# A change to a kernel

A Trainium2 kernel in raw Bass. Each change is traced through the code before it is run; then its result is given, and at the end why.

## The inputs

From the reference program:

~~~python
kernel_name = 'mk_flamingo_gated_d1_seqx_r8_0289f3'
~~~

The reference program's inputs, by name, type and shape:

~~~text
x: float32 [32, 64, 512]
ctx_4096: float32 [32, 64, 512]
fside_Bx32xSxS2_0: float32 [32, 32, 64, 64]
mask_BxSxS2_bk0: bool [32, 64, 64]
g_xattn: float32 [1]
g_ffn: float32 [1]
L0_xattn_Wq: float32 [512, 4096]
L0_xattn_Wk: float32 [512, 4096]
L0_xattn_Wv: float32 [512, 4096]
L0_xattn_Wo: float32 [4096, 512]
L0_ffn_weight: float32 [512, 512]
L0_ffn_bias: float32 [512]
L0_ffn_lora_A: float32 [3, 16, 512]
L0_ffn_lora_B: float32 [3, 512, 16]
L0_ffn_lora_start_indices: int32 [4]
~~~

## The kernel

This version passes the check below. Parts that the changes do not touch are left out, as marked.

~~~python
from contextlib import ExitStack
import numpy as np
import concourse.bass as bass
from concourse import mybir
F32 = mybir.dt.float32
F32R = mybir.dt.float32r
I32 = mybir.dt.int32
U8 = mybir.dt.uint8
ALU = mybir.AluOpType
ACT = mybir.ActivationFunctionType
X = mybir.AxisListType.X
P = 128
NB = 32
S = 64
D = 512
H = 32
DH = 128
NL = 3
R = 16
C = D // P
HALVES = 2
T = NB * S // HALVES
TILES = T // P
BLK = 512
BLOCKS = T // BLK
PB = BLK // P
HG = 2
G = H // HG
STAGES = BLOCKS * HG
SCALE = float(DH) ** -0.5
EPS = 1e-5
MASKED = -1e30
CTX_PIECES = BLOCKS * C
LOADED = CTX_PIECES + C
PIECES = LOADED + 2
STAGE_BUFS = 4
def flamingo_block(nc, x, ctxt, pair_bias, mask, wq, wk, wv, wo, g_xattn, g_ffn, wf, fbias, lora_a, lora_b,
                   lora_starts, lora_const, out):
    with ExitStack() as ctx:
        def sb(name, shape, dt=F32):
            return ctx.enter_context(nc.sbuf_tensor(name, shape, dt))
        def pb(name):
            return ctx.enter_context(nc.psum_tensor(name, [P, 512], F32))
        def sem(name):
            return ctx.enter_context(nc.semaphore(name))
        xt = [sb(f"xt_{p}", [P, C, T], F32R) for p in ("hi", "lo")]
        ct = [sb(f"ct_{p}", [P, C, T], F32R) for p in ("hi", "lo")]
        acc = sb("acc", [P, TILES, D])
        raw_q, raw_k, raw_v = (sb(f"raw_{m}", [P, C, HG * DH]) for m in "qkv")
        raw_o = sb("raw_o", [P, HG, D])
        q_w, k_w, v_w = ([sb(f"w{m}_{p}", [P, C, HG * DH], F32R) for p in ("hi", "lo")] for m in "qkv")
        o_w = [sb(f"wo_{p}", [P, HG, D], F32R) for p in ("hi", "lo")]
        qt = [sb(f"qt_{p}", [P, BLK], F32R) for p in ("hi", "lo")]
        kt = [sb(f"kt_{p}", [P, BLK], F32R) for p in ("hi", "lo")]
        v = [[sb(f"v{b}_{p}", [P, PB, HG * DH], F32R) for p in ("hi", "lo")] for b in range(2)]
        ot = [sb(f"ot_{p}", [P, HG, BLK], F32R) for p in ("hi", "lo")]
        pt = [sb(f"pt_{p}", [P, PB, P], F32R) for p in ("hi", "lo")]
        raw_bias = [sb(f"raw_bias{b}", [P, HG, PB, S]) for b in range(BLOCKS)]
        bias_m = [sb(f"bias_m{b}", [P, PB, S]) for b in range(2)]
        score = sb("score", [P, PB, S])
        shifted = sb("shifted", [P, PB, S])
        expd = sb("expd", [P, PB, S])
        prob = sb("prob", [P, PB, P])
        row_max = sb("row_max", [P, PB])
        row_sum = sb("row_sum", [P, PB])
        row_inv = sb("row_inv", [P, PB])
        row_scale = sb("row_scale", [P, PB])
        mask_u8 = sb("mask_u8", [P, TILES, S], U8)
# ... lines 69 to 72 left out
        stage = [sb(f"stage{i}", [P, 512]) for i in range(STAGE_BUFS)]
        xn = [sb(f"xn{i}", [P, D]) for i in range(2)]
        stats = sb("stats", [P, TILES, 6])
        mean_var = sb("mean_var", [P, TILES, 2])
        std = sb("std", [P, TILES])
        rstd = sb("rstd", [P, TILES])
# ... lines 79 to 89 left out
        seg_j = sb("seg_j", [P, NB])
        use = sb("use", [P, NB])
        f_w = [c[:, :, 0:512] for c in ct]
        a_w = [c[:, :, 512:640] for c in ct]
        b_w = [c[:, :, 640:768] for c in ct]
        lo_t = ot
        q_bank, k_bank, s_bank, t_bank, pv_bank = (pb(f"{m}_bank") for m in ("q", "k", "s", "t", "pv"))
        vo_bank = [pb(f"vo_bank{i}") for i in range(3)]
        ln_bank = [vo_bank[2], pv_bank]
        y_bank = [q_bank, k_bank]
        l_bank = [s_bank, t_bank]
        raw_q_in, raw_k_in, raw_v_in, raw_o_in = (sem(f"raw_{m}_in") for m in "qkvo")
        bias_in = [sem(f"bias_in{b}") for b in range(BLOCKS)]
        x_in = [sem(f"x_in{i}") for i in range(TILES)]
        stage_in = [sem(f"stage_in{i}") for i in range(STAGE_BUFS)]
        mask_in, gate_in, fb_in, starts_in, const_in = (
            sem(f"{m}_in") for m in ("mask", "gate", "fb", "starts", "const"))
        stored = [sem(f"stored{i}") for i in range(2)]
        q_ps, k_ps, v_ps, s_ps, t_ps, pv_ps, o_ps, xt_ps, lora_ps, y_ps = (
            sem(f"{m}_ps") for m in ("q", "k", "v", "s", "t", "pv", "o", "xt", "lora", "y"))
        q_hi, k_hi, v_hi, pt_hi, ot_hi, xt_hi, stage_hi, lora_hi, wq_hi, wk_hi, wv_hi, wo_hi = (
            sem(f"{m}_hi") for m in ("q", "k", "v", "pt", "ot", "xt", "stage", "lora", "wq", "wk", "wv", "wo"))
        q_lo, k_lo, v_lo, pt_lo, ot_lo, xt_lo, stage_lo, lora_lo, wq_lo, wk_lo, wv_lo, wo_lo = (
            sem(f"{m}_lo") for m in ("q", "k", "v", "pt", "ot", "xt", "stage", "lora", "wq", "wk", "wv", "wo"))
        gate_done, exp_done, std_done = sem("gate_done"), sem("exp_done"), sem("std_done")
        score_done, max_done, shift_done, sum_done, inv_done, rscale_done, prob_done = (
            sem(f"{m}_done") for m in ("score", "max", "shift", "sum", "inv", "rscale", "prob"))
        acc_done, stats_done, aggr_done, rstd_done, xn_done, u_done, y_done = (
            sem(f"{m}_done") for m in ("acc", "stats", "aggr", "rstd", "xn", "u", "y"))
        ident_done, zero_done, seg_done, mask_done, kept_done, eps_done, fb_done = (
            sem(f"{m}_done") for m in ("ident", "zero", "seg", "mask", "kept", "eps", "fb"))
        bias_done, yb_done = sem("bias_done"), sem("yb_done")
        lora_a_in, lora_b_in, g1_in = sem("lora_a_in"), sem("lora_b_in"), sem("g1_in")
        def mm3(pe, to, left, right, first, last):
            pe.matmul(to, left[0], right[0], start=first, stop=False)
            pe.matmul(to, left[0], right[1], start=False, stop=False)
            return pe.matmul(to, left[1], right[0], start=False, stop=last)
        def parts(pair, *at):
            return [p[at] for p in pair]
        def cols(i, n):
            return slice(i * n, (i + 1) * n)
        def by(bank, n):
            return bank[:, :].rearrange("p (a b) -> p a b", a=n)
        def f32(part):
            return part.bitcast(F32)
        block = ctx.enter_context(nc.Block())
        @block.sync
        def _(sp):
            def load(to, src, at, done):
                sp.dma_start(to, src[bass.ds(at, 1)].rearrange("a p f -> (a p) f")).then_inc(done, 16)
            def flat(t):
                return t[:, :, :].rearrange("p a b -> p (a b)")
            def flat4(t):
                return t[:, :, :, :].rearrange("p a b c -> p (a b c)")
            def x_and_context(half, b):
                for j in range(C * b, C * b + C):
                    load(acc[:, j, :], x, TILES * half + j, x_in[j])
                    sp.wait_ge(stage_lo, PIECES * half + max(j - STAGE_BUFS + 1, 0))
                    load(stage[j % STAGE_BUFS][:, :], ctxt, CTX_PIECES * half + j, stage_in[j % STAGE_BUFS])
            def next_group(gg, group, bias_at):
                sp.wait_ge(wq_hi, 2 * gg + 2)
                sp.wait_ge(wq_lo, 2 * gg + 2)
                load(flat(raw_q), wq, group, raw_q_in)
                sp.wait_ge(wk_hi, 2 * gg + 2)
                sp.wait_ge(wk_lo, 2 * gg + 2)
                load(flat(raw_k), wk, group, raw_k_in)
                sp.wait_ge(wv_hi, 2 * gg + 2)
                sp.wait_ge(wv_lo, 2 * gg + 2)
                load(flat(raw_v), wv, group, raw_v_in)
                sp.wait_ge(bias_done, STAGES * gg + 2)
                load(flat4(raw_bias[0]), pair_bias, bias_at, bias_in[0])
                sp.wait_ge(wo_hi, 2 * gg + 2)
                sp.wait_ge(wo_lo, 2 * gg + 2)
                load(flat(raw_o), wo, group, raw_o_in)
                sp.wait_ge(bias_done, STAGES * gg + 4)
                load(flat4(raw_bias[1]), pair_bias, bias_at + 1, bias_in[1])
            sp.dma_start(g_in[:, 0:1], g_xattn.to_broadcast([P, 1])).then_inc(gate_in, 16)
# ... lines 167 to 169 left out
            with sp.Fori(0, HALVES) as half:
                sp.wait_ge(y_done, TILES * half)
                sp.wait_ge(kept_done, half)
                sp.wait_ge(mask_done, half)
# ... lines 174 to 182 left out
                for i in range(TILES):
                    sp.wait_ge(y_done, TILES * half + i + 1)
                    sp.dma_start(out[bass.ds(TILES * half + i, 1)].rearrange("a p f -> (a p) f"),
                                 y_out[i % 2][:, :]).then_inc(stored[i % 2], 16)
# ... lines 187 to 189 left out
        def _(pe):
            def v_tiles(t, u, grp, tb):
                bank = vo_bank[u]
                pe.wait_ge(wv_lo, 2 * grp + 2)
                for i in range(2):
                    tile = PB * tb + 2 * u + i
                    for c in range(C):
                        mm = mm3(pe, bank[:, cols(i, 256)], parts(ct, slice(None), c, cols(tile, P)),
                                 parts(v_w, slice(None), c, slice(None)), c == 0, c == C - 1)
                mm.then_inc(v_ps, 1)
            def out_tile(p):
                bank = vo_bank[(2 + p) % 3]
                for h in range(HG):
                    mm = mm3(pe, bank[:, :], parts(ot, slice(None), h, cols(p, P)),
                             parts(o_w, slice(None), h, slice(None)), h == 0, h == HG - 1)
                mm.then_inc(o_ps, 1)
            def slot(gg, s, now=True, before=True, first=False, out_before=True):
                n, t, grp = STAGES * gg + s, BLOCKS * gg + s // 2, gg + s // STAGES
                h, tb = s % HG, s // 2 % BLOCKS
                if now:
                    tokens = cols(tb, BLK)
                    for w, w_lo, src, bank, lo, done in ((q_w, wq_lo, xt, q_bank, q_lo, q_ps),
                                                         (k_w, wk_lo, ct, k_bank, k_lo, k_ps)):
                        pe.wait_ge(w_lo, 2 * grp + 1 + h)
                        pe.wait_ge(lo, n)
                        for c in range(C):
                            mm = mm3(pe, bank[:, :], parts(w, slice(None), c, cols(h, DH)),
                                     parts(src, slice(None), c, tokens), c == 0, c == C - 1)
                        mm.then_inc(done, 1)
                def block_product(u):
                    if s % 2 == 0 and now:
                        if u == 0 and not first:
                            pe.wait_ge(acc_done, PB * (t - 1))
                        v_tiles(t, u, grp, tb)
                    if s % 2 == 1 and out_before:
                        if u == 0:
                            pe.wait_ge(ot_lo, n - 1)
                            pe.wait_ge(wo_lo, 2 * (gg + (s // 2 - 1) // 2) + 2)
                            pe.wait_ge(acc_done, PB * (t - 1))
                        for p in (2 * u, 2 * u + 1):
                            if p in (1, 2) and now:
                                pe.wait_ge(v_lo, 2 * t + p)
                            if p == 3:
                                pe.wait_ge(acc_done, PB * (t - 1) + 1)
                            out_tile(p)
                block_product(0)
                if before:
                    pe.wait_ge(prob_done, n)
                    pe.wait_ge(pt_lo, n - 1)
                    for p in range(PB):
                        mm = pe.transpose(t_bank[:, cols(p, P)], prob[:, p, :], ident[:, :])
                    mm.then_inc(t_ps, 1)
                block_product(1)
                if now:
                    pe.wait_ge(q_lo, n + 1)
                    pe.wait_ge(k_lo, n + 1)
                    pe.wait_ge(score_done, n)
                    for p in range(PB):
                        mm = mm3(pe, s_bank[:, cols(p, P)], parts(qt, slice(None), cols(p, P)),
                                 parts(kt, slice(None), cols(p, P)), True, True)
                    mm.then_inc(s_ps, 1)
                if before:
                    vb, vh = v[(s - 1) // 2 % 2], (s - 1) % HG
                    pe.wait_ge(v_lo, 2 * (BLOCKS * gg + (s - 1) // 2) + 2)
                    pe.wait_ge(pt_lo, n)
                    pe.wait_ge(ot_lo, n - 1)
                    for p in range(PB):
                        mm = mm3(pe, pv_bank[:, cols(p, P)], parts(vb, slice(None), p, cols(vh, DH)),
                                 parts(pt, slice(None), p, slice(None)), True, True)
                    mm.then_inc(pv_ps, 1)
            def transposes(run, i):
                pe.wait_ge(xn_done, TILES * run + i + 1)
                pe.wait_ge(xt_lo, TILES * run + max(i - 1, 0))
                for c in range(C):
                    mm = pe.transpose(ln_bank[i % 2][:, cols(c, P)], xn[i % 2][:, cols(c, P)], ident[:, :])
                mm.then_inc(xt_ps, 1)
            def lora_inner(half, b):
                pe.wait_ge(xt_lo, TILES * (2 * half + 1) + PB * (b + 1))
                for c in range(C):
                    mm = mm3(pe, l_bank[b][:, :], parts(a_w, slice(None), c, slice(None)),
                             parts(xt, slice(None), c, cols(b, BLK)), c == 0, c == C - 1)
                mm.then_inc(lora_ps, 1)
            def dense(half, i):
                pe.wait_ge(y_done, TILES * half + max(i - 1, 0))
                pe.wait_ge(lora_lo, BLOCKS * half + i // PB + 1)
                for c in range(C):
                    mm3(pe, y_bank[i % 2][:, :], parts(xt, slice(None), c, cols(i, P)),
                        parts(f_w, slice(None), c, slice(None)), c == 0, False)
                mm3(pe, y_bank[i % 2][:, :], parts(lo_t, slice(None), i // PB, cols(i % PB, P)), b_w,
                    False, True).then_inc(y_ps, 1)
            pe.wait_ge(ident_done, 2)
            with pe.Fori(0, HALVES) as half:
# ... lines 282 to 310 left out
        def _(act):
            def hi(to, src, done, func=ACT.Copy, **kw):
                act.activation(to, src, func, **kw).then_inc(done, 1)
            def weights_qk(grp, h):
                for raw, arrived, to, ps, done in ((raw_q, raw_q_in, q_w, q_ps, wq_hi),
                                                   (raw_k, raw_k_in, k_w, k_ps, wk_hi)):
                    act.wait_ge(arrived, 16 * (grp + 1))
                    if h == 1:
                        act.wait_ge(ps, STAGES * grp)
                    hi(to[0][:, :, cols(h, DH)], raw[:, :, cols(h, DH)], done)
            def weights_v(grp):
                act.wait_ge(raw_v_in, 16 * (grp + 1))
                for u in range(2):
                    hi(v_w[0][:, cols(u, 2), :], raw_v[:, cols(u, 2), :], wv_hi)
            def weights_o(grp):
                act.wait_ge(raw_o_in, 16 * (grp + 1))
                act.wait_ge(o_ps, BLOCKS * PB * grp)
                for u in range(HG):
                    hi(o_w[0][:, u, :], raw_o[:, u, :], wo_hi, scale=gate[:, 0:1])
            def slot(gg, s, now=True, before=True, first=False):
                n, t, grp = STAGES * gg + s, BLOCKS * gg + s // 2, gg + s // STAGES
                tb = s // 2 % BLOCKS
                if now:
                    act.wait_ge(s_ps, n)
                    act.wait_ge(q_ps, n + 1)
                    hi(qt[0][:, :], q_bank[:, :], q_hi)
                    act.wait_ge(k_ps, n + 1)
                    hi(kt[0][:, :], k_bank[:, :], k_hi)
                    if s % STAGES == 0:
                        weights_qk(grp, 1)
                    if s % STAGES == 2:
                        weights_qk(grp + 1, 0)
                        weights_o(grp)
                    if s % STAGES == 3:
                        weights_v(grp + 1)
                if now and s % 2 == 0:
                    if not first:
                        act.wait_ge(pv_ps, 2 * (t - 1))
                    act.wait_ge(v_ps, 2 * t + 1)
                    hi(v[tb][0][:, 0:2, :], by(vo_bank[0], 2), v_hi)
                if before:
                    act.wait_ge(pv_ps, n - 1)
                    act.wait_ge(t_ps, n)
                    hi(pt[0][:, :, :], by(t_bank, PB), pt_hi)
                if now and s % 2 == 0:
                    act.wait_ge(v_ps, 2 * t + 2)
                    hi(v[tb][0][:, 2:4, :], by(vo_bank[1], 2), v_hi)
                if before:
                    act.wait_ge(o_ps, PB * (BLOCKS * gg + (s - 1) // 2))
                    act.wait_ge(pv_ps, n)
                    hi(ot[0][:, (s - 1) % HG, :], pv_bank[:, :], ot_hi)
                if now:
                    act.wait_ge(sum_done, n)
                    act.wait_ge(prob_done, n)
                    act.wait_ge(shift_done, n + 1)
                    hi(expd[:, :, :], shifted[:, :, :], exp_done, ACT.Exp)
            def deviations(run, b):
                act.wait_ge(aggr_done, TILES * run + PB * (b + 1))
                act.activation(std[:, cols(b, PB)], mean_var[:, cols(b, PB), 1], ACT.Sqrt,
                               bias=eps[:, 0:1]).then_inc(std_done, 1)
            def turned(run, i):
                act.wait_ge(xt_ps, TILES * run + i + 1)
                hi(xt[0][:, :, cols(i, P)], by(ln_bank[i % 2], C), xt_hi)
            def stage_loaded(half, j):
                act.wait_ge(stage_in[j % STAGE_BUFS], 16 * (LOADED // STAGE_BUFS * half + j // STAGE_BUFS + 1))
            def context_piece(half, j):
                stage_loaded(half, j)
                hi(ct[0][:, j % C, cols(j // C, BLK)], stage[j % STAGE_BUFS][:, :], stage_hi)
# ... lines 379 to 381 left out
            act.wait_ge(eps_done, 1)
            act.dma_start(raw_v[:, :, :].rearrange("p a b -> p (a b)"), wv[0]).then_inc(raw_v_in, 16)
            act.dma_start(raw_bias[0][:, :, :, :].rearrange("p a b c -> p (a b c)"), pair_bias[0]).then_inc(bias_in[0], 16)
            act.dma_start(raw_o[:, :, :].rearrange("p a b -> p (a b)"), wo[0]).then_inc(raw_o_in, 16)
            act.dma_start(raw_bias[1][:, :, :, :].rearrange("p a b c -> p (a b c)"), pair_bias[1]).then_inc(bias_in[1], 16)
            act.dma_start(starts_i[:, :], lora_starts.to_broadcast([P, NL + 1])).then_inc(starts_in, 16)
# ... lines 388 to 395 left out
            with act.Fori(0, HALVES) as half:
# ... lines 397 to 414 left out
                act.wait_ge(v_ps, 2 * BLOCKS * G * (half + 1))
                act.wait_ge(k_ps, STAGES * G * (half + 1))
                for j in range(CTX_PIECES, LOADED):
                    stage_loaded(half, j)
# ... lines 419 to 423 left out
                slot(G * half + (G - 1), 4, now=False)
                act.wait_ge(q_ps, STAGES * G * (half + 1))
                for b in range(BLOCKS):
                    deviations(2 * half + 1, b)
                for b in range(BLOCKS):
                    for i in range(PB * b, PB * b + PB):
                        turned(2 * half + 1, i)
                    if b == 0:
                        act.wait_ge(o_ps, PB * BLOCKS * G * (half + 1))
                        act.wait_ge(u_done, BLOCKS * half + 1)
                        hi(lo_t[0][:, 0, :], lora_u[:, :], lora_hi)
                act.wait_ge(u_done, BLOCKS * half + 2)
                hi(lo_t[0][:, 1, :], lora_u[:, :], lora_hi)
        @block.vector
        def _(dve):
            def lo(to, src, of, done):
                dve.tensor_tensor(to, src, f32(of), ALU.subtract).then_inc(done, 1)
            def lo_scaled(to, src, scale, of, done):
                dve.scalar_tensor_tensor(out=to, in0=src, scalar=scale, in1=f32(of), op0=ALU.mult,
                                         op1=ALU.subtract).then_inc(done, 1)
            def slot(gg, s, now=True, before=True, out_before=True):
                n, t, grp = STAGES * gg + s, BLOCKS * gg + s // 2, gg + s // STAGES
                tb = s // 2 % BLOCKS
                if now:
                    dve.wait_ge(q_hi, n + 1)
                    lo(qt[1][:, :], q_bank[:, :], qt[0][:, :], q_lo)
                    dve.wait_ge(k_hi, n + 1)
                    lo(kt[1][:, :], k_bank[:, :], kt[0][:, :], k_lo)
                    if s % STAGES == 2:
                        for u in range(HG):
                            dve.wait_ge(wo_hi, 2 * grp + 1 + u)
                            lo_scaled(o_w[1][:, u, :], raw_o[:, u, :], gate[:, 0:1], o_w[0][:, u, :], wo_lo)
                def block_product(u):
                    if now and s % 2 == 0:
                        dve.wait_ge(v_hi, 2 * t + 1 + u)
                        lo(v[tb][1][:, cols(u, 2), :], by(vo_bank[u], 2), v[tb][0][:, cols(u, 2), :], v_lo)
                    if out_before and s % 2 == 1:
                        if u == 0:
                            dve.wait_ge(acc_done, PB * (t - 1))
                        for p in (2 * u, 2 * u + 1):
                            dve.wait_ge(o_ps, PB * (t - 1) + p + 1)
                            tile = PB * ((s // 2 - 1) % BLOCKS) + p
                            dve.tensor_tensor(acc[:, tile, :], vo_bank[(2 + p) % 3][:, :], acc[:, tile, :],
                                              ALU.add).then_inc(acc_done, 1)
                block_product(0)
                if before:
                    dve.wait_ge(pt_hi, n)
                    lo(pt[1][:, :, :], by(t_bank, PB), pt[0][:, :, :], pt_lo)
                block_product(1)
                if now:
                    dve.wait_ge(bias_done, n + 1)
                    dve.wait_ge(shift_done, n)
                    dve.wait_ge(s_ps, n + 1)
                    for b in range(2):
                        rows = cols(b, S)
                        mm = dve.scalar_tensor_tensor(out=score[rows, :, :], in0=by(s_bank, PB)[rows, :, rows],
                                                      scalar=SCALE, in1=bias_m[s % 2][rows, :, :],
                                                      op0=ALU.mult, op1=ALU.add)
                    mm.then_inc(score_done, 1)
                    dve.wait_ge(score_done, n + 1)
                    dve.tensor_reduce(row_max[:, :], score[:, :, :], X, ALU.max).then_inc(max_done, 1)
                if before:
                    dve.wait_ge(ot_hi, n)
                    lo(ot[1][:, (s - 1) % HG, :], pv_bank[:, :], ot[0][:, (s - 1) % HG, :], ot_lo)
                if now:
                    dve.wait_ge(exp_done, n + 1)
                    dve.tensor_reduce(row_sum[:, :], expd[:, :, :], X, ALU.add).then_inc(sum_done, 1)
                    dve.wait_ge(sum_done, n + 1)
                    dve.reciprocal(row_inv[:, :], row_sum[:, :]).then_inc(inv_done, 1)
                    dve.wait_ge(inv_done, n + 1)
                    dve.tensor_tensor(row_scale[:, :], row_inv[:, :], row_kept[:, cols(tb, PB)],
                                      ALU.mult).then_inc(rscale_done, 1)
            def statistics(run, b):
                for i in range(PB * b, PB * b + PB):
                    dve.bn_stats(stats[:, i, :], acc[:, i, :]).then_inc(stats_done, 1)
                all_four = TILES * run + PB * (b + 1)
                dve.lower_val(all_four)
                dve.wait_ge(seg_done, 1)
                dve.wait_ge(stats_done, all_four)
                for i in range(PB * b, PB * b + PB):
                    dve.bn_aggr(mean_var[:, i, :], stats[:, i, :]).then_inc(aggr_done, 1)
            def invert(run, b):
                dve.wait_ge(std_done, BLOCKS * run + b + 1)
                dve.reciprocal(rstd[:, cols(b, PB)], std[:, cols(b, PB)]).then_inc(rstd_done, 1)
                dve.wait_ge(rstd_done, BLOCKS * run + b + 1)
            def normalise(run, i):
                dve.wait_ge(xt_ps, TILES * run + max(i - 1, 0))
                dve.tensor_scalar(xn[i % 2][:, :], acc[:, i, :], mean_var[:, i, 0:1], rstd[:, i:i + 1],
                                  ALU.subtract, ALU.mult).then_inc(xn_done, 1)
            def turned(run, i):
                dve.wait_ge(xt_hi, TILES * run + i + 1)
                lo(xt[1][:, :, cols(i, P)], by(ln_bank[i % 2], C), xt[0][:, :, cols(i, P)], xt_lo)
            def norm_tiles(run, b):
                for i in range(PB * b, PB * b + PB):
                    normalise(run, i)
                    if i > PB * b:
                        turned(run, i - 1)
                turned(run, PB * b + PB - 1)
            def lora_use(half, b):
                dve.wait_ge(lora_ps, BLOCKS * half + b + 1)
                dve.wait_ge(seg_done, 2 * NL + 3)
                batches = use[:, bass.ds(2 * TILES * half + 2 * PB * b, 2 * PB)]
                dve.tensor_tensor(lora_u[:, :].rearrange("p (b s) -> p b s", b=2 * PB), by(l_bank[b], 2 * PB),
                                  batches.unsqueeze(2).to_broadcast([P, 2 * PB, S]), ALU.mult).then_inc(u_done, 1)
                dve.wait_ge(lora_hi, BLOCKS * half + b + 1)
                lo(lo_t[1][:, b, :], lora_u[:, :], lo_t[0][:, b, :], lora_lo)
            def context_piece(half, j):
                dve.wait_ge(stage_hi, PIECES * half + j + 1)
                at = (slice(None), j % C, cols(j // C, BLK))
                lo(ct[1][at], stage[j % STAGE_BUFS][:, :], ct[0][at], stage_lo)
            dve.memset(eps[:, :], EPS).then_inc(eps_done, 1)
            dve.memset(prob[:, :, :], 0.0).then_inc(zero_done, 1)
            dve.memset(raw_a[:, :, :], 0.0).then_inc(zero_done, 1)
            dve.memset(raw_b[:, :], 0.0).then_inc(zero_done, 1)
            dve.wait_ge(gate_done, 1)
            dve.wait_ge(fb_in, 16)
            dve.tensor_scalar(fb[:, :], fb[:, :], gate[:, 1:2], None, ALU.mult).then_inc(fb_done, 1)
            dve.wait_ge(starts_in, 16)
            dve.wait_ge(const_in, 16)
            dve.tensor_copy(starts_f[:, :], starts_i[:, :]).then_inc(seg_done, 1)
            dve.wait_ge(seg_done, 1)
            dve.tensor_scalar(seg[:, :], lconst[:, 0:NB], starts_f[:, 0:1], None, ALU.is_ge).then_inc(seg_done, 1)
            for j in range(1, NL + 1):
                dve.wait_ge(seg_done, 2 * j)
                dve.tensor_scalar(seg_j[:, :], lconst[:, 0:NB], starts_f[:, j:j + 1], None, ALU.is_ge).then_inc(seg_done, 1)
                dve.wait_ge(seg_done, 2 * j + 1)
                dve.tensor_tensor(seg[:, :], seg[:, :], seg_j[:, :], ALU.add).then_inc(seg_done, 1)
            dve.wait_ge(seg_done, 2 * NL + 2)
            dve.tensor_scalar(use[:, :], seg[:, :], lconst[:, NB:NB + 1], None, ALU.is_equal).then_inc(seg_done, 1)
            with dve.Fori(0, HALVES) as half:
# ... lines 554 to 563 left out
                dve.wait_ge(mask_in, 16 * (half + 1))
                dve.tensor_reduce(row_kept[:, :], mask_u8[:, :, :], X, ALU.max).then_inc(kept_done, 1)
                dve.wait_ge(kept_done, half + 1)
                slot(G * half, 0, before=False)
# ... lines 568 to 577 left out
                for j in range(CTX_PIECES, LOADED):
                    dve.wait_ge(stage_hi, PIECES * half + j + 1)
                    c = j - CTX_PIECES
                    lo_scaled(f_w[1][:, c, :], stage[j % STAGE_BUFS][:, :], gate[:, 1:2], f_w[0][:, c, :], stage_lo)
                dve.wait_ge(stage_hi, PIECES * half + LOADED + 1)
                lo(a_w[1], raw_a[:, :, :], a_w[0], stage_lo)
                dve.wait_ge(stage_hi, PIECES * half + LOADED + 2)
                lo_scaled(b_w[1], raw_b[:, :].rearrange("p (a b) -> p a b", a=C), gate[:, 1:2], b_w[0], stage_lo)
                slot(G * half + (G - 1), 4, now=False)
                slot(G * half + (G - 1), 5, now=False, before=False)
                run = 2 * half + 1
                dve.wait_ge(acc_done, PB * BLOCKS * G * (half + 1))
                for b in range(BLOCKS):
                    statistics(run, b)
# ... lines 592 to 598 left out
                for i in range(TILES):
# ... lines 600 to 604 left out
                    dve.tensor_tensor(y_out[i % 2][:, :], y_bank[i % 2][:, :], acc[:, i, :],
                                      ALU.add).then_inc(y_done, 1)
        @block.gpsimd
        def _(pool):
            def lo(to, src, of, done):
                pool.tensor_tensor(to, src, f32(of), ALU.subtract).then_inc(done, 1)
            def weights_qk(grp, h):
                for raw, w, w_hi, w_lo in ((raw_q, q_w, wq_hi, wq_lo), (raw_k, k_w, wk_hi, wk_lo)):
                    pool.wait_ge(w_hi, 2 * grp + 1 + h)
                    at = (slice(None), slice(None), cols(h, DH))
                    lo(w[1][at], raw[at], w[0][at], w_lo)
            def weights_v(grp):
                for u in range(2):
                    pool.wait_ge(wv_hi, 2 * grp + 1 + u)
                    lo(v_w[1][:, cols(u, 2), :], raw_v[:, cols(u, 2), :], v_w[0][:, cols(u, 2), :], wv_lo)
            def slot(gg, s, first=False):
                n, grp = STAGES * gg + s, gg + s // STAGES
                tb = s // 2 % BLOCKS
                pool.wait_ge(prob_done, n)
                pool.wait_ge(bias_in[tb], 16 * (grp + 1))
                if not first:
                    pool.wait_ge(score_done, n - 1)
                pool.tensor_tensor(bias_m[s % 2][:, :, :], raw_bias[tb][:, s % HG, :, :],
                                   mask_add[:, cols(tb, PB), :], ALU.add).then_inc(bias_done, 1)
                if s % STAGES == 0:
                    weights_qk(grp, 1)
                if s % STAGES == 2:
                    weights_qk(grp + 1, 0)
                if s % STAGES == 3:
                    weights_v(grp + 1)
                pool.wait_ge(exp_done, n)
                pool.wait_ge(max_done, n + 1)
                pool.tensor_tensor(shifted[:, :, :], score[:, :, :],
                                   row_max[:, :].unsqueeze(2).to_broadcast([P, PB, S]),
                                   ALU.subtract).then_inc(shift_done, 1)
                pool.wait_ge(t_ps, n)
                pool.wait_ge(rscale_done, n + 1)
                for b in range(2):
                    rows = cols(b, S)
                    last = pool.tensor_tensor(prob[rows, :, rows], expd[rows, :, :],
                                              row_scale[rows, :].unsqueeze(2).to_broadcast([S, PB, S]), ALU.mult)
                last.then_inc(prob_done, 1)
            pool.memset(ident[:, :], 0.0).then_inc(ident_done, 1)
            pool.wait_ge(ident_done, 1)
            pool.affine_select(out=ident[:, :], in_=ident[:, :], compare_op=ALU.not_equal, fill=1.0, base=0,
                               pattern=[[-1, P]], channel_multiplier=1).then_inc(ident_done, 1)
            weights_qk(0, 0)
            weights_v(0)
            with pool.Fori(0, HALVES) as half:
                mask_loads = 16 * (half + 1)
                pool.lower_val(mask_loads)
                pool.wait_ge(zero_done, 1)
                pool.wait_ge(mask_in, mask_loads)
                pool.tensor_scalar(mask_add[:, :, :], mask_u8[:, :, :], -1.0, -MASKED, ALU.add,
                                   ALU.mult).then_inc(mask_done, 1)
                pool.wait_ge(mask_done, half + 1)
                slot(G * half, 0, first=True)
                slot(G * half, 1)
                with pool.Fori(0, G - 1) as g:
                    for s in range(2, STAGES + 2):
                        slot(G * half + g, s)
                slot(G * half + (G - 1), 2)
                slot(G * half + (G - 1), 3)
                pool.wait_ge(fb_done, 1)
                for i in range(TILES):
                    pool.wait_ge(xn_done, TILES * (2 * half + 1) + i + 1)
                    pool.tensor_tensor(acc[:, i, :], acc[:, i, :], fb[:, :], ALU.add).then_inc(yb_done, 1)
_OUTS = [((NB, S, D), "float32")]
def kernel(**inputs):
    import numpy as _np
# ... lines 675 to 678 left out
    def by_group(w):
        return w.reshape(C, P, G, HG * DH).transpose(2, 1, 0, 3).reshape(G, P, C * HG * DH)
    bias = a["fside_Bx32xSxS2_0"].reshape(HALVES, BLOCKS, PB, 2, G, HG, S, S)
    mask = a["mask_BxSxS2_bk0"].reshape(HALVES, TILES, 2, S, S)
    arrays = {
# ... lines 684 to 698 left out
        "lora_const": _np.concatenate([_np.tile(_np.arange(NB, dtype=_np.float32), (P, 1)),
# ... lines 700 to 703 left out
    args = [nc.dram_tensor(k, v.shape, _mybir.dt.from_np(v.dtype), kind="ExternalInput").ap()
            for k, v in arrays.items()]
    args.append(nc.dram_tensor("out_0", (HALVES * TILES, P, D), _mybir.dt.float32, kind="ExternalOutput").ap())
# ... lines 707 to 710 left out
~~~

## The check

Each version is built for the chip and then run in the instruction-level simulator with its race detector on. The run must end, and the outputs must be finite and agree with the reference within bounds. A version can fail by a data race, a semaphore race, a deadlock, NaN or inf, wrong values, a read of memory that it has not written, or a refusal by the build. The simulator fills memory that was never written with NaN and refuses most reads of bytes that still belong to an earlier tile.

## Change 1, to the kernel above

~~~diff
--- before.py
+++ after.py
@@ -51,14 +51,16 @@
         q_w, k_w, v_w = ([sb(f"w{m}_{p}", [P, C, HG * DH], F32R) for p in ("hi", "lo")] for m in "qkv")
         o_w = [sb(f"wo_{p}", [P, HG, D], F32R) for p in ("hi", "lo")]
         qt = [sb(f"qt_{p}", [P, BLK], F32R) for p in ("hi", "lo")]
-        kt = [sb(f"kt_{p}", [P, BLK], F32R) for p in ("hi", "lo")]
+        kt = sb("kt", [P, PB, 2, P], F32R)
         v = [[sb(f"v{b}_{p}", [P, PB, HG * DH], F32R) for p in ("hi", "lo")] for b in range(2)]
         ot = [sb(f"ot_{p}", [P, HG, BLK], F32R) for p in ("hi", "lo")]
-        pt = [sb(f"pt_{p}", [P, PB, P], F32R) for p in ("hi", "lo")]
+        pt = sb("pt", [P, PB, 2, P], F32R)
         raw_bias = [sb(f"raw_bias{b}", [P, HG, PB, S]) for b in range(BLOCKS)]
         bias_m = [sb(f"bias_m{b}", [P, PB, S]) for b in range(2)]
         score = sb("score", [P, PB, S])
         shifted = sb("shifted", [P, PB, S])
+        score_b = sb("score_b", [P, PB, S])
+        attn = sb("attn", [P, BLK])
         expd = sb("expd", [P, PB, S])
         prob = sb("prob", [P, PB, P])
         row_max = sb("row_max", [P, PB])
@@ -93,11 +95,16 @@
         a_w = [c[:, :, 512:640] for c in ct]
         b_w = [c[:, :, 640:768] for c in ct]
         lo_t = ot
-        q_bank, k_bank, s_bank, t_bank, pv_bank = (pb(f"{m}_bank") for m in ("q", "k", "s", "t", "pv"))
-        vo_bank = [pb(f"vo_bank{i}") for i in range(3)]
-        ln_bank = [vo_bank[2], pv_bank]
+        q_bank, k_bank = pb("q_bank"), pb("k_bank")
+        vo_bank = [pb(f"vo_bank{i}") for i in range(2)]
+        s_two = ctx.enter_context(nc.psum_tensor("s_two", [P, PB, 2, P], F32))
+        pv_two = ctx.enter_context(nc.psum_tensor("pv_two", [P, PB, 2, P], F32))
+        s_half, pv_half = ([two[:, 2 * i:2 * i + 2, :, :].rearrange("p a b c -> p (a b c)") for i in range(2)]
+                           for two in (s_two, pv_two))
+        t_bank = pv_half[0]
+        ln_bank = pv_half
         y_bank = [q_bank, k_bank]
-        l_bank = [s_bank, t_bank]
+        l_bank = s_half
         raw_q_in, raw_k_in, raw_v_in, raw_o_in = (sem(f"raw_{m}_in") for m in "qkvo")
         bias_in = [sem(f"bias_in{b}") for b in range(BLOCKS)]
         x_in = [sem(f"x_in{i}") for i in range(TILES)]
@@ -107,15 +114,15 @@
         stored = [sem(f"stored{i}") for i in range(2)]
         q_ps, k_ps, v_ps, s_ps, t_ps, pv_ps, o_ps, xt_ps, lora_ps, y_ps = (
             sem(f"{m}_ps") for m in ("q", "k", "v", "s", "t", "pv", "o", "xt", "lora", "y"))
-        q_hi, k_hi, v_hi, pt_hi, ot_hi, xt_hi, stage_hi, lora_hi, wq_hi, wk_hi, wv_hi, wo_hi = (
-            sem(f"{m}_hi") for m in ("q", "k", "v", "pt", "ot", "xt", "stage", "lora", "wq", "wk", "wv", "wo"))
+        q_hi, k_hi, v_hi, pt_hi, ot_b, ot_hi, xt_hi, stage_hi, lora_hi, wq_hi, wk_hi, wv_hi, wo_hi = (
+            sem(f"{m}_hi") for m in ("q", "k", "v", "pt", "ot_b", "ot", "xt", "stage", "lora", "wq", "wk", "wv", "wo"))
         q_lo, k_lo, v_lo, pt_lo, ot_lo, xt_lo, stage_lo, lora_lo, wq_lo, wk_lo, wv_lo, wo_lo = (
             sem(f"{m}_lo") for m in ("q", "k", "v", "pt", "ot", "xt", "stage", "lora", "wq", "wk", "wv", "wo"))
         gate_done, exp_done, std_done = sem("gate_done"), sem("exp_done"), sem("std_done")
-        score_done, max_done, shift_done, sum_done, inv_done, rscale_done, prob_done = (
-            sem(f"{m}_done") for m in ("score", "max", "shift", "sum", "inv", "rscale", "prob"))
-        acc_done, stats_done, aggr_done, rstd_done, xn_done, u_done, y_done = (
-            sem(f"{m}_done") for m in ("acc", "stats", "aggr", "rstd", "xn", "u", "y"))
+        score_b_done, score_done, max_done, shift_done, sum_done, inv_done, rscale_done, prob_done = (
+            sem(f"{m}_done") for m in ("score_b", "score", "max", "shift", "sum", "inv", "rscale", "prob"))
+        ot_sum, acc_done, stats_done, aggr_done, rstd_done, xn_done, u_done, y_done = (
+            sem(f"{m}_done") for m in ("ot_sum", "acc", "stats", "aggr", "rstd", "xn", "u", "y"))
         ident_done, zero_done, seg_done, mask_done, kept_done, eps_done, fb_done = (
             sem(f"{m}_done") for m in ("ident", "zero", "seg", "mask", "kept", "eps", "fb"))
         bias_done, yb_done = sem("bias_done"), sem("yb_done")
@@ -130,6 +137,9 @@
             return slice(i * n, (i + 1) * n)
         def by(bank, n):
             return bank[:, :].rearrange("p (a b) -> p a b", a=n)
+        def both(pe, to, left, right):
+            pe.matmul(to, left[0], right, start=True, stop=False)
+            return pe.matmul(to, left[1], right, start=False, stop=True)
         def f32(part):
             return part.bitcast(F32)
         block = ctx.enter_context(nc.Block())
@@ -198,7 +208,7 @@
                                  parts(v_w, slice(None), c, slice(None)), c == 0, c == C - 1)
                 mm.then_inc(v_ps, 1)
             def out_tile(p):
-                bank = vo_bank[(2 + p) % 3]
+                bank = vo_bank[p % 2]
                 for h in range(HG):
                     mm = mm3(pe, bank[:, :], parts(ot, slice(None), h, cols(p, P)),
                              parts(o_w, slice(None), h, slice(None)), h == 0, h == HG - 1)
@@ -225,17 +235,16 @@
                         if u == 0:
                             pe.wait_ge(ot_lo, n - 1)
                             pe.wait_ge(wo_lo, 2 * (gg + (s // 2 - 1) // 2) + 2)
-                            pe.wait_ge(acc_done, PB * (t - 1))
                         for p in (2 * u, 2 * u + 1):
-                            if p in (1, 2) and now:
-                                pe.wait_ge(v_lo, 2 * t + p)
-                            if p == 3:
-                                pe.wait_ge(acc_done, PB * (t - 1) + 1)
+                            if p < 2 and now:
+                                pe.wait_ge(v_lo, 2 * t + p + 1)
+                            if p >= 2 or not now:
+                                pe.wait_ge(acc_done, PB * (t - 1) + p - 1)
                             out_tile(p)
                 block_product(0)
                 if before:
                     pe.wait_ge(prob_done, n)
-                    pe.wait_ge(pt_lo, n - 1)
+                    pe.wait_ge(ot_sum, n - 1)
                     for p in range(PB):
                         mm = pe.transpose(t_bank[:, cols(p, P)], prob[:, p, :], ident[:, :])
                     mm.then_inc(t_ps, 1)
@@ -245,17 +254,14 @@
                     pe.wait_ge(k_lo, n + 1)
                     pe.wait_ge(score_done, n)
                     for p in range(PB):
-                        mm = mm3(pe, s_bank[:, cols(p, P)], parts(qt, slice(None), cols(p, P)),
-                                 parts(kt, slice(None), cols(p, P)), True, True)
+                        mm = both(pe, s_two[:, p, :, :], parts(qt, slice(None), cols(p, P)), kt[:, p, :, :])
                     mm.then_inc(s_ps, 1)
                 if before:
                     vb, vh = v[(s - 1) // 2 % 2], (s - 1) % HG
                     pe.wait_ge(v_lo, 2 * (BLOCKS * gg + (s - 1) // 2) + 2)
                     pe.wait_ge(pt_lo, n)
-                    pe.wait_ge(ot_lo, n - 1)
                     for p in range(PB):
-                        mm = mm3(pe, pv_bank[:, cols(p, P)], parts(vb, slice(None), p, cols(vh, DH)),
-                                 parts(pt, slice(None), p, slice(None)), True, True)
+                        mm = both(pe, pv_two[:, p, :, :], parts(vb, slice(None), p, cols(vh, DH)), pt[:, p, :, :])
                     mm.then_inc(pv_ps, 1)
             def transposes(run, i):
                 pe.wait_ge(xn_done, TILES * run + i + 1)
@@ -335,7 +341,7 @@
                     act.wait_ge(q_ps, n + 1)
                     hi(qt[0][:, :], q_bank[:, :], q_hi)
                     act.wait_ge(k_ps, n + 1)
-                    hi(kt[0][:, :], k_bank[:, :], k_hi)
+                    hi(kt[:, :, 0, :], by(k_bank, PB), k_hi)
                     if s % STAGES == 0:
                         weights_qk(grp, 1)
                     if s % STAGES == 2:
@@ -351,14 +357,17 @@
                 if before:
                     act.wait_ge(pv_ps, n - 1)
                     act.wait_ge(t_ps, n)
-                    hi(pt[0][:, :, :], by(t_bank, PB), pt_hi)
+                    hi(pt[:, :, 0, :], by(t_bank, PB), pt_hi)
                 if now and s % 2 == 0:
                     act.wait_ge(v_ps, 2 * t + 2)
                     hi(v[tb][0][:, 2:4, :], by(vo_bank[1], 2), v_hi)
                 if before:
+                    act.wait_ge(ot_lo, n - 1)
+                    act.wait_ge(pv_ps, n)
+                    act.activation(by(attn, PB), pv_two[:, :, 1, :], ACT.Copy).then_inc(ot_b, 1)
                     act.wait_ge(o_ps, PB * (BLOCKS * gg + (s - 1) // 2))
-                    act.wait_ge(pv_ps, n)
-                    hi(ot[0][:, (s - 1) % HG, :], pv_bank[:, :], ot_hi)
+                    act.wait_ge(ot_sum, n)
+                    hi(ot[0][:, (s - 1) % HG, :], attn[:, :], ot_hi)
                 if now:
                     act.wait_ge(sum_done, n)
                     act.wait_ge(prob_done, n)
@@ -448,7 +457,7 @@
                     dve.wait_ge(q_hi, n + 1)
                     lo(qt[1][:, :], q_bank[:, :], qt[0][:, :], q_lo)
                     dve.wait_ge(k_hi, n + 1)
-                    lo(kt[1][:, :], k_bank[:, :], kt[0][:, :], k_lo)
+                    lo(kt[:, :, 1, :], by(k_bank, PB), kt[:, :, 0, :], k_lo)
                     if s % STAGES == 2:
                         for u in range(HG):
                             dve.wait_ge(wo_hi, 2 * grp + 1 + u)
@@ -463,28 +472,30 @@
                         for p in (2 * u, 2 * u + 1):
                             dve.wait_ge(o_ps, PB * (t - 1) + p + 1)
                             tile = PB * ((s // 2 - 1) % BLOCKS) + p
-                            dve.tensor_tensor(acc[:, tile, :], vo_bank[(2 + p) % 3][:, :], acc[:, tile, :],
+                            dve.tensor_tensor(acc[:, tile, :], vo_bank[p % 2][:, :], acc[:, tile, :],
                                               ALU.add).then_inc(acc_done, 1)
                 block_product(0)
                 if before:
                     dve.wait_ge(pt_hi, n)
-                    lo(pt[1][:, :, :], by(t_bank, PB), pt[0][:, :, :], pt_lo)
+                    lo(pt[:, :, 1, :], by(t_bank, PB), pt[:, :, 0, :], pt_lo)
                 block_product(1)
                 if now:
                     dve.wait_ge(bias_done, n + 1)
                     dve.wait_ge(shift_done, n)
                     dve.wait_ge(s_ps, n + 1)
-                    for b in range(2):
-                        rows = cols(b, S)
-                        mm = dve.scalar_tensor_tensor(out=score[rows, :, :], in0=by(s_bank, PB)[rows, :, rows],
-                                                      scalar=SCALE, in1=bias_m[s % 2][rows, :, :],
-                                                      op0=ALU.mult, op1=ALU.add)
-                    mm.then_inc(score_done, 1)
-                    dve.wait_ge(score_done, n + 1)
+                    for part, to, plus, done in ((1, score_b, bias_m[s % 2], score_b_done),
+                                                 (0, score, score_b, score_done)):
+                        for b in range(2):
+                            rows = cols(b, S)
+                            last = dve.scalar_tensor_tensor(out=to[rows, :, :], in0=s_two[rows, :, part, rows],
+                                                            scalar=SCALE, in1=plus[rows, :, :],
+                                                            op0=ALU.mult, op1=ALU.add)
+                        last.then_inc(done, 1)
+                        dve.wait_ge(done, n + 1)
                     dve.tensor_reduce(row_max[:, :], score[:, :, :], X, ALU.max).then_inc(max_done, 1)
                 if before:
-                    dve.wait_ge(ot_hi, n)
-                    lo(ot[1][:, (s - 1) % HG, :], pv_bank[:, :], ot[0][:, (s - 1) % HG, :], ot_lo)
+                    dve.wait_ge(ot_b, n)
+                    dve.tensor_tensor(by(attn, PB), pv_two[:, :, 0, :], by(attn, PB), ALU.add).then_inc(ot_sum, 1)
                 if now:
                     dve.wait_ge(exp_done, n + 1)
                     dve.tensor_reduce(row_sum[:, :], expd[:, :, :], X, ALU.add).then_inc(sum_done, 1)
@@ -617,6 +628,9 @@
                 for u in range(2):
                     pool.wait_ge(wv_hi, 2 * grp + 1 + u)
                     lo(v_w[1][:, cols(u, 2), :], raw_v[:, cols(u, 2), :], v_w[0][:, cols(u, 2), :], wv_lo)
+            def attention_lo(n, s):
+                pool.wait_ge(ot_hi, n)
+                lo(ot[1][:, (s - 1) % HG, :], attn[:, :], ot[0][:, (s - 1) % HG, :], ot_lo)
             def slot(gg, s, first=False):
                 n, grp = STAGES * gg + s, gg + s // STAGES
                 tb = s // 2 % BLOCKS
@@ -637,6 +651,10 @@
                 pool.tensor_tensor(shifted[:, :, :], score[:, :, :],
                                    row_max[:, :].unsqueeze(2).to_broadcast([P, PB, S]),
                                    ALU.subtract).then_inc(shift_done, 1)
+                if not first:
+                    attention_lo(n, s)
+                if not first:
+                    pool.wait_ge(ot_lo, n)
                 pool.wait_ge(t_ps, n)
                 pool.wait_ge(rscale_done, n + 1)
                 for b in range(2):
@@ -665,6 +683,8 @@
                         slot(G * half + g, s)
                 slot(G * half + (G - 1), 2)
                 slot(G * half + (G - 1), 3)
+                pool.wait_ge(prob_done, STAGES * G * (half + 1))
+                attention_lo(STAGES * G * (half + 1), STAGES)
                 pool.wait_ge(fb_done, 1)
                 for i in range(TILES):
                     pool.wait_ge(xn_done, TILES * (2 * half + 1) + i + 1)
~~~

### Trace

1. The diff in order.
 - `kt` and `pt` become single tiles `[P, PB, 2, P]`, hi at index 0 and lo at index 1. `score_b` and `attn` are new SBUF.
 - PSUM becomes `q_bank`, `k_bank`, two `vo_bank`, `s_two` and `pv_two`. `t_bank` and `ln_bank` lie in `pv_half`, and `l_bank` is `s_half`.
 - Semaphores `ot_b`, `score_b_done` and `ot_sum` are new. Helper `both` is new.
 - PE: `out_tile` uses `p % 2` with new v/acc waits, transposes wait `ot_sum`, and scores and pv use `both`; the pv wait on `ot_lo` goes.
 - ACT: copies pv part 1 to `attn`, later splits `attn` into `ot[0]`.
 - DVE: two score passes; adds pv part 0 into `attn`.
 - Pool: `attention_lo` makes `ot[1]`, in each slot but the first, and once at the tail.

2. PSUM space. `[P,4,2,128]` fp32 is 4096 bytes, two banks. The total is 2 + 2 + 2 + 2 = 8 banks, exactly full. `both` writes 256 fp32 at `p`, 1 KiB, so p = 0,1 sit in the first bank and p = 2,3 in the second; no output crosses a bank.

3. SBUF space. Printed tiles of the old version: xt and ct 65536, acc 16384, raw q/k/v/o 16384, q/k/v/o weights 32768, qt and kt 8192, v 16384, ot 8192, pt 4096, raw_bias and bias_m 6144, score/shifted/expd/prob 5120, mask_u8 512, stage 8192, xn 4096, the small ones 640. Sum 192640. The left-out declarations can only be sized from use: mask_add, fb, raw_a, raw_b, lora_u at 2048 each, two y_out 4096, ident 512, smalls about 350, near 15200. With 3072 added the sum is about 210900 against about 208 KiB. It fits narrowly, with the hidden part an estimate.

4. Arithmetic and flags. Part 0 of `both` is (l_hi + l_lo)·r_hi and part 1 is (l_hi + l_lo)·r_lo. Their sum holds all three old products and lo·lo. Does `start=True` at p = 1 damage p = 0 in the same bank? It clears bits, not data, as the Trainium skill's PSUM page says, and p = 0 has already had both its matmuls. No harm. The score passes add SCALE·part 1 + bias, then SCALE·part 0: the right value.

5. Operands. `in0=s_two[rows, :, part, rows]` is one PSUM input, `plus` is SBUF on the same start partition. `pv_two[:, :, 1, :]` spans two banks; the skill's advanced page allows a read over several banks. Pool touches only `attn` and `ot`, both SBUF. PSUM writes stay with PE.

6. Scores, slot n. PE waits `score_done >= n` before overwriting `s_two`. On DVE both passes precede that increment, part 1 first and with `dve.wait_ge(done, n + 1)` between. `score_b` is written before it is read, all 128 rows by the two `b` halves. `score` is rewritten after `shift_done >= n`; `bias_m` is reused by Pool after `score_done >= n - 1`, which follows its reader. Clean.

7. `kt` and `pt`. ACT writes `kt` hi after `s_ps >= n`; DVE writes lo after `k_hi >= n + 1`; PE reads after `k_lo >= n + 1`. `pt` hi follows `pv_ps >= n - 1`, lo follows `pt_hi >= n`, PE reads after `pt_lo >= n`. No half is unwritten at its first read.

8. `t_bank` inside `pv_two`. At n = 1 the wait is `ot_sum >= 0`; at n = 5 it is 4. `ot_sum` n-1 follows DVE's part 0 read and, through `ot_b`, ACT's part 1 read, so slot n's transposes find both banks drained. The pv product then overwrites `t_bank`: `pt_lo >= n` follows both transposed-probability reads. The removed `ot_lo` wait is replaced by `ot_sum`.

9. `attn`. ACT waits `ot_lo >= n - 1`, meaning Pool's previous read has finished and, through `ot_hi`, ACT's own. ACT writes, DVE waits `ot_b >= n` and adds, ACT waits `ot_sum >= n` and makes `ot[0]`, Pool waits `ot_hi >= n` and makes `ot[1]`. For block reuse at s = 3, ACT waits `o_ps` = 4·(BLOCKS·gg + 1), so block 0's readers are done; Pool inherits that through `ot_hi`.

10. `vo_bank` with two banks. Slot s = 3, t = 1: p = 0 waits `v_lo >= 3`, p = 1 waits 4, the two v halves in banks 0 and 1. p = 2 waits `acc_done >= 1`, p = 3 waits 2, the readers of p = 0 and 1. Is the dropped `acc_done >= PB*(t-1)` needed for p = 0? The even slot's `v_tiles` already waited for it. In the tail slot 5, `now` false, p = 0 waits PB·(t-1) - 1, the previous block's p = 2 in bank 0; p = 1 waits PB·(t-1), its p = 3. Correct on every trip.

11. Deadlock. PE's p = 2 needs DVE's p = 0 add, in DVE's first `block_product`, before its `pt_hi` wait. Transposes come between on PE, so `pt_hi` can follow. DVE's score needs `s_ps`, after PE's fourth out tile, which needs only two adds. ACT then waits `ot_sum`, for which DVE needs scores, max and `ot_b`, none needing this slot's exp. Pool issues `shifted` before waiting `ot_hi`; ACT reaches `ot_hi` before exp. `prob` comes last. No cycle.

12. Counts. G = 16, STAGES = 4, so 64 per half. Pool slots 1..63 raise `ot_lo` to 63; the tail call `attention_lo(64, 4)` gives 64 with index 3 % 2 = 1. PE slot 5 waits `ot_lo >= 64`. Half 1 slot 1 has n = 65: ACT waits 64, PE waits `ot_sum >= 64`. Met. Each new semaphore has one incrementing engine.

13. Layer norm and LoRA banks. Run 2·half + 1 transposes wait `xn_done`, which follows all `acc_done`, hence all `pv_two` reads. LoRA uses `s_half`, separate from `pv_half`; half 1 scores follow PE's `lora_lo` wait. `lo_t[1]` against Pool's later `ot[1]`: Pool's path runs through `pv_ps`, after dense products on PE.

14. First run into slot 1: tile 6 lies in `pv_half[0]`, which slot 1's transposes overwrite after `prob_done >= 1`. If DVE's `turned` calls all precede its slot 0, `rscale_done` carries the order. If block 1's normalisation sits after slot 0, the old `pv_bank` was still guarded by `pt_lo`, the new transposes would not be. The placement is in left-out lines (554 to 563, 568 to 577, 282 to 310), so this stays open and is not counted as a fault.

15. Weighing. No printed line gives a failure. The riskiest new access is the transpose into `t_bank` within `pv_two`, closed in steady state by `pe.wait_ge(ot_sum, n - 1)`. Remaining doubts are the hidden layer norm placement (a data race) and the narrow SBUF margin. The forecast is a pass.

Verdict before the run: it passes the check (chance of passing: 73 in 100).

### Result

The version passed the check.

## Why change 1 passed

A near version failed with a data race:

~~~text
RaceCondition: Serialization hazard (Pool instruction with Q7 core 4 reading SBUF partitions 64-79 then Pool instruction with Q7 core 0 reading SBUF partitions 64-79): the earlier instruction is Pool instruction #21 and engine Pool is only synchronized with Pool instructions through #20 when the current instruction issues; two Q7 cores both reading, or both writing, the same 16 SBUF partitions at the same time can corrupt data and hang the Pool engine (seen on trn2 hardware). Make the Pool engine wait for the earlier instruction's completion before it issues the current one.
Earlier instruction:
[cut]
~~~

From that version to this one:

~~~diff
--- before.py
+++ after.py
@@ -654,4 +654,6 @@
                 if not first:
                     attention_lo(n, s)
+                if not first:
+                    pool.wait_ge(ot_lo, n)
                 pool.wait_ge(t_ps, n)
                 pool.wait_ge(rscale_done, n + 1)
~~~

The easiest place to break is Pool's new subtraction in `attention_lo(n, s)`, followed by the `prob` products. `attn[:, :]` starts at partition 0, so core 4 reads partitions 64-79. The second product reads `expd[rows, :, :]` with `rows = cols(1, S)`. It starts at 64, and cores count from the operand's start, so core 0 reads those same partitions.

`pool.wait_ge(rscale_done, n + 1)` proves only that `shifted` completed, through exp, sum and reciprocal. `shifted` is issued before `attention_lo`. `t_ps` at n proves nothing about it either. `pool.wait_ge(ot_lo, n)` waits on the increment carried by the subtraction itself.

The near version lacks only that wait. Its message names core 4 and then core 0 on partitions 64-79, with Pool synchronized through #20 and not #21. The message does not name the code lines; likely #20 is `shifted` and #21 the subtraction.

In the kernel before the change, `shifted` was the last full-height Pool read before `prob`, and the `rscale_done` chain covered it. At the tail, `pool.wait_ge(prob_done, STAGES * G * (half + 1))` covers the reverse order.

The rule on two cores reading the same 16 partitions comes from the message. The Trainium skill's GPSIMD page adds that consecutive Pool instructions are no barrier between cores. The near version was not run on a chip.

The trace in hindsight. The forecast was right, but the trace never examined the deciding hazard: which Q7 cores read which partitions in consecutive Pool instructions. Step 5 checked only that `attn` and `ot` are in SBUF. Steps 9 and 12 followed `ot_lo` as data and count, and did not mention Pool's own wait on it.

The printed SBUF sum of 192640 bytes, the growth of 3072 and the 64 `ot_lo` increments per half all recount.

Step 3 estimated left-out declarations; the pass settles that the build found space. Steps 13 and 14 rested partly on left-out lines. Step 14's open doubt about layer norm in `pv_half[0]` raised no race in the simulator; the pass says nothing about the chip.

To carry over. When a full-height Pool instruction is inserted before a Pool instruction whose operand starts at another partition, map the Q7 cores from each start and check that a wait covers the inserted instruction's own completion, even if both only read.
